# A change to a kernel

A Trainium2 kernel in Tile for eight cores. Each change is traced through the code before it is run; then its result is given, and at the end why.

## The inputs

From the reference program:

~~~python
kernel_name = 'mk_conv_preact_d1_conv_nhwc256_90a124'
_drawn_inputs = setup_float32
def setup_float32(seed: int = 0):
    np.random.seed(seed)
    _w = jnp.asarray
    def _rec_inputs():
        import jax
        import jax.numpy as jnp
        _gk = jax.random.key(0)
        x = -0.0003929 + 0.9999 * jax.random.normal(jax.random.fold_in(_gk, 1), (16, 64, 64, 256), jnp.float32)
        return x
    x = _rec_inputs()
    def _L0_conv_setup():
        import jax, jax.numpy as jnp
        import numpy as np
        B, H, W, C = (16, 64, 64, 256)
        key = jax.random.key(0)
        k1, k2, k3 = jax.random.split(key, 3)
        x = jax.random.normal(k1, (B, H, W, C), dtype=jnp.float32)
        W_qkv = jax.random.normal(k2, (C, 3 * C), dtype=jnp.float32) / np.sqrt(C)
        W_out = jax.random.normal(k3, (C, C), dtype=jnp.float32) / np.sqrt(C)
        b_out = jnp.zeros((C,), dtype=jnp.float32)
        return {'x': x, 'W_qkv': W_qkv, 'W_out': W_out, 'b_out': b_out}
    _L0_conv_all = _L0_conv_setup()
    _L0_conv_in = {k: v for k, v in _L0_conv_all.items() if k in ('W_qkv', 'W_out', 'b_out', )}
    del _L0_conv_all
    return {
        "x": x,
        "L0_conv_W_qkv": _L0_conv_in["W_qkv"],
        "L0_conv_W_out": _L0_conv_in["W_out"],
        "L0_conv_b_out": _L0_conv_in["b_out"],
    }
def setup_float32(seed=0):
    import zlib
    import numpy as np
    out = dict(_drawn_inputs(seed))
    spreads = {'L0_conv_b_out': (0.0, 0.1)}
    factors = {}
    for name, (base, spread) in spreads.items():
        noise = np.random.default_rng([zlib.crc32(name.encode()), seed]).standard_normal(out[name].shape)
        drawn = base * np.exp(spread * noise) if base else spread * noise
        out[name] = jnp.asarray(drawn.astype(out[name].dtype))
    for name, factor in factors.items():
        out[name] = (out[name] * factor).astype(out[name].dtype)
    return out
def setup_inputs():
    return {k: jnp.asarray(v).astype(jnp.bfloat16) for k, v in setup_float32(0).items()}
~~~

## The kernel

This version passes the check below.

~~~python
import re
import ml_dtypes
import numpy as np
from concourse import bass, mybir
from concourse.libnrt import PhysicalAddress, logical_to_physical_core_id
from concourse.replica_groups import get_dma_mask_from_physical
GROUPS = [list(range(8))]
WAVES = [4] * 8
LAND = 6
HALVES = 2
PIECES = tuple((i, i + 1) for i in range(7))
DEPTH = 4
BF = mybir.dt.bfloat16
F32 = mybir.dt.float32
ALU = mybir.AluOpType
ACTF = mybir.ActivationFunctionType
WARM = 15
LO, HI = 1e-20, 1e20
def _order():
    o = []
    text = """d0 warm tr00 tr01 x3 wa x3 sa0 s0 g0 tr10 x2 tr11 x3 d1 h100 bprep0 wb x2 w0 h101 b11 k00 sa1 k01 tr20 s1 g1 t00
        t01 send0 y0 d2 bprep1 w1 tr21 k10 bpreq0 b20 k11 b21 c00 c10 c20 ca0 t10 sa2 s2 g2 c30 t11 fh000 cb0 fh010 fh001
        send1 o000 bprep2 fh011 o001 f01 w2 z000 tr30 o010 k20 o011 z001 bpreq1 tr31 c01 c11 k21 h300 h301 c21 bpreq2 t20 h310 c31
        t21 send2 z010 z011 h311 sa3 ca1 cb1 f10 s3 g3 o10 f11 o11 tr40 bprep3 w3 c02 c12 z10 h400 tr41 h401"""
    last = len(WAVES) - 1
    for i in range(2, last + 1):
        p, n, q, u = i - 1, i + 1, i + 2, i + 3
        text += f" k{n}0" * (n <= last) + f" c0{i}" * (i > 2) + f" h{q}10 h{q}11 sa{q}" * (q <= last) + f" k{n}1" * (n <= last)
        text += f" c1{i}" * (i > 2) + " q" * (i == last) + f" s{q} g{q}" * (q <= last) + f" tr{u}0" * (u <= last)
        text += f" c2{i}" + f" bpreq{n} t{n}0" * (n <= last) + f" c3{i}" + f" t{n}1 send{n}" * (n <= last)
        text += f" h{u}00 h{u}01" * (u <= last) + f" z{p}1 ca{i} cb{i}" + f" bprep{q} w{q}" * (q <= last)
        text += f" f{i}0 o{i}0 f{i}1" + f" tr{u}1" * (u <= last) + f" o{i}1"
        text += f" z{i}0"
    text += f" v z{last}1 end"
    for s in text.split():
        m = re.fullmatch(r"(warm|end|wa|wb|sa|ca|cb|fh|send|bprep|bpreq|tr|c|[ktfodbxwhsgzyqvp])(\d*)", s)
        name, digits = m.groups()
        if name == "c":
            name, digits = "c" + digits[0], digits[1:]
        o.append((name, int(digits)) if name == "x" else (name, *(int(d) for d in digits)))
    return o
ORDER = _order()
def input_shard_spec():
    return {}
def _phys(arm, rank):
    chip0 = arm.logical - arm.logical % 8
    return logical_to_physical_core_id(chip0 + rank, arm.node_id_4, trn_type="TRN2")
def _fallback(tc, xrows, orows, *, ident, gmat, wqkv, wqT, wvo, wqs, bout, ones, ident2):
    nc = tc.nc
    X = mybir.AxisListType.X
    with (
        tc.sbuf_pool(name="fx", bufs=1) as fx,
        tc.sbuf_pool(name="fs", bufs=2) as fs,
        tc.psum_pool(name="fp", bufs=2) as fp,
        tc.psum_pool(name="fT", bufs=1) as fT,
        tc.For_i(0, 16, 1) as b,
    ):
        xt = fx.tile([128, 32, 258], BF, name="fxt")
        xT = fx.tile([128, 2, 4096], BF, name="fxT")
        kT = fx.tile([128, 2, 4096], F32, name="fkT")
        eT = fx.tile([128, 2, 4096], BF, name="feT")
        ex = fx.tile([128, 32, 256], BF, name="fex")
        res = fx.tile([128, 32, 256], BF, name="fres")
        nc.vector.memset(xt[:, :, 255:257], 1.0)
        nc.sync.dma_start(
            out=xt[:, :, 0:256], in_=xrows[bass.ds(b * 4096, 4096), :].rearrange("(p t) c -> p t c", t=32)
        )
        for j in range(32):
            ps = fp.tile([128, 2, 128], BF, name="fa")
            for cc in range(2):
                nc.tensor.transpose(ps[:, cc, :], xt[:, j, cc * 128 : (cc + 1) * 128], ident[:])
            nc.scalar.copy(xT[:, :, j * 128 : (j + 1) * 128], ps[:])
        bs = fs.tile([128, 2, 8, 6], F32, name="fbs")
        st = fs.tile([128, 2, 3], F32, name="fst")
        gst = fs.tile([128, 2, 3], F32, name="fgst")
        a = fs.tile([128, 2], F32, name="fa2")
        for cc in range(2):
            for h in range(8):
                nc.vector.bn_stats(bs[:, cc, h, :], xT[:, cc, h * 512 : (h + 1) * 512])
            nc.vector.bn_aggr(st[:, cc, 0:2], bs[:, cc, :, :].rearrange("p k s -> p (k s)"))
        nc.vector.tensor_tensor(st[:, :, 2], st[:, :, 0], st[:, :, 0], ALU.mult)
        ps = fp.tile([128, 2, 3], F32, name="fb")
        nc.tensor.matmul(
            ps[:].rearrange("p c s -> p (c s)"), lhsT=gmat[:], rhs=st[:].rearrange("p c s -> p (c s)"),
            start=True, stop=True,
        )
        nc.vector.tensor_copy(gst[:], ps[:])
        nc.vector.tensor_tensor(a[:], gst[:, :, 0], gst[:, :, 0], ALU.mult)
        nc.vector.tensor_tensor(a[:], gst[:, :, 2], a[:], ALU.subtract)
        nc.vector.tensor_tensor(a[:], gst[:, :, 1], a[:], ALU.add)
        nc.vector.tensor_scalar(a[:], a[:], 0.0, 1e-5, ALU.max, ALU.add)
        nc.scalar.activation(a[:], a[:], ACTF.Ln)
        nc.scalar.activation(a[:], a[:], ACTF.Exp, scale=-0.5)
        wk = fs.tile([128, 2, 256], BF, name="fwk")
        nm = fs.tile([128, 2], F32, name="fnm")
        mb = fs.tile([128, 2, 2], BF, name="fmb")
        bw = fs.tile([128, 2, 256], F32, name="fbw")
        nc.vector.tensor_scalar(nm[:], gst[:, :, 0], -1.0, None, ALU.mult)
        nc.vector.tensor_copy(mb[:, :, 0], gst[:, :, 0])
        nc.vector.tensor_scalar(mb[:, :, 1], mb[:, :, 0], -1.0, None, ALU.mult)
        for cc in range(2):
            nc.vector.tensor_scalar(wk[:, cc, :], wqkv[:, cc, 256:512], a[:, cc : cc + 1], None, ALU.mult)
            nc.vector.tensor_scalar(bw[:, cc, :], wqs[:], nm[:, cc : cc + 1], a[:, cc : cc + 1], ALU.mult, ALU.mult)
        mx = fs.tile([128, 2, 9], F32, name="fmx")
        for dc in range(2):
            for h in range(8):
                ps = fp.tile([128, 512], F32, name="fb")
                for cc in range(2):
                    nc.tensor.matmul(
                        ps[:], lhsT=wk[:, cc, dc * 128 : (dc + 1) * 128], rhs=xT[:, cc, h * 512 : (h + 1) * 512],
                        start=cc == 0, stop=cc == 1,
                    )
                nc.vector.tensor_copy(kT[:, dc, h * 512 : (h + 1) * 512], ps[:])
                nc.vector.reduce_max(mx[:, dc, h : h + 1], kT[:, dc, h * 512 : (h + 1) * 512], X)
            nc.vector.reduce_max(mx[:, dc, 8:9], mx[:, dc, 0:8], X)
            nc.vector.tensor_scalar(mx[:, dc, 8:9], mx[:, dc, 8:9], -1.0, None, ALU.mult)
            for h in range(8):
                nc.scalar.activation(
                    eT[:, dc, h * 512 : (h + 1) * 512], kT[:, dc, h * 512 : (h + 1) * 512], ACTF.Exp,
                    bias=mx[:, dc, 8:9],
                )
        for j in range(32):
            ps = fp.tile([128, 2, 128], BF, name="fa")
            for dc in range(2):
                nc.tensor.transpose(ps[:, dc, :], eT[:, dc, j * 128 : (j + 1) * 128], ident[:])
            nc.scalar.copy(ex[:, j, :].rearrange("p (d f) -> p d f", d=2), ps[:])
        rc = fs.tile([128, 2], F32, name="frc")
        tn = fs.tile([128, 2, 256], BF, name="ftn")
        for dc in range(2):
            T = fT.tile([128, 257], F32, name=f"fT{dc}")
            for j in range(32):
                nc.tensor.matmul(
                    T[:], lhsT=ex[:, j, dc * 128 : (dc + 1) * 128], rhs=xt[:, j, 0:257], start=j == 0, stop=j == 31
                )
            nc.vector.reciprocal(rc[:, dc : dc + 1], T[:, 256:257])
            nc.vector.tensor_scalar(tn[:, dc, :], T[:, 0:256], rc[:, dc : dc + 1], None, ALU.mult)
        rt = fs.tile([128, 2, 256], BF, name="frt")
        m2 = fs.tile([128, 2, 256], BF, name="fm2")
        bias = fs.tile([128, 256], F32, name="fbias")
        ps = fp.tile([128, 2, 256], F32, name="fb")
        for cc in range(2):
            for dc in range(2):
                nc.tensor.matmul(
                    ps[:, cc, :], lhsT=tn[:, dc, cc * 128 : (cc + 1) * 128], rhs=wqT[:, dc, :],
                    start=dc == 0, stop=dc == 1,
                )
        for cc in range(2):
            nc.vector.scalar_tensor_tensor(rt[:, cc, :], ps[:, cc, :], a[:, cc : cc + 1], bw[:, cc, :], ALU.mult, ALU.add)
        ps = fp.tile([128, 2, 256], F32, name="fb")
        for qc in range(2):
            for cc in range(2):
                nc.tensor.matmul(
                    ps[:, qc, :], lhsT=rt[:, cc, qc * 128 : (qc + 1) * 128], rhs=wvo[:, cc, :],
                    start=cc == 0, stop=cc == 1,
                )
        for qc in range(2):
            nc.vector.scalar_tensor_tensor(
                m2[:, qc, :], ps[:, qc, :], a[:, qc : qc + 1], ident2[:, qc, :], ALU.mult, ALU.add
            )
        ps = fp.tile([128, 256], F32, name="fb")
        nc.tensor.matmul(ps[:], lhsT=ones[0:1, 0:128], rhs=bout[:], start=True, stop=False)
        for i, rhs in ((0, ident2), (1, m2)):
            for qc in range(2):
                nc.tensor.matmul(
                    ps[:], lhsT=mb[:, qc, i : i + 1].to_broadcast([128, 128]), rhs=rhs[:, qc, :],
                    start=False, stop=i == 1 and qc == 1,
                )
        nc.scalar.copy(bias[:], ps[:])
        for j in range(32):
            ps = fp.tile([128, 256], F32, name="fb")
            for cc in range(2):
                nc.tensor.matmul(
                    ps[:], lhsT=xT[:, cc, j * 128 : (j + 1) * 128], rhs=m2[:, cc, :], start=cc == 0, stop=cc == 1
                )
            nc.vector.tensor_tensor(res[:, j, :], ps[:], bias[:], ALU.add)
        nc.sync.dma_start(
            out=orows[bass.ds(b * 4096, 4096), :].rearrange("(p t) c -> p t c", t=32), in_=res[:]
        )
def kernel(tc, ins, outs):
    nc = tc.nc
    x = ins["x"]
    out = outs[0]
    xrows = x.rearrange("b h w c -> (b h w) c")
    orows = out.rearrange("b h w c -> (b h w) c")
    pid = nc.sync.partition_id()
    gs = sorted({g for g in WAVES})
    ident_np = np.eye(128, dtype=np.float32).astype(ml_dtypes.bfloat16)
    g_np = np.kron(np.eye(16), np.ones((8, 8)) / 8.0).astype(np.float32)
    sel_np = np.zeros((8, 48, 4 * len(gs)), np.float32)
    for gi, g in enumerate(gs):
        for p in range(8):
            for r in range(8):
                if r // g == p // g:
                    for s in range(6):
                        sel_np[p, r * 6 + s, gi * 4 + s // 3 * 2 + min(s % 3, 1)] = 1.0 / g
    ident_d = nc.inline_tensor(ident_np, name="ident_c")
    g_d = nc.inline_tensor(g_np, name="gmat_c")
    sel_d = nc.inline_tensor(sel_np.reshape(8 * 48, 4 * len(gs)), name="sel_c")
    waves = []
    b0 = 0
    for g in WAVES:
        waves.append((g, b0, 4096 // g, 8 // g))
        b0 += 8 // g
    assert b0 == 16
    wave_first = []
    n = 0
    for g, b, n_w, nch in waves:
        wave_first.append(n)
        n += nch
    nw = len(waves)
    E = mybir.EngineType
    with tc.sbuf_pool(name="const", bufs=1) as cp:
        ident = cp.tile([128, 128], BF, name="ident")
        gmat = cp.tile([128, 128], F32, name="gmat")
        wqkv = cp.tile([128, 2, 768], BF, name="wqkv")
        wout = cp.tile([128, 2, 256], BF, name="wout")
        sel = cp.tile([48, 4 * len(gs)], F32, name="sel")
        bout = cp.tile([1, 256], BF, name="bout")
        ones = cp.tile([128, 512], BF, name="ones")
        ident2 = cp.tile([128, 2, 256], BF, name="ident2")
        wqT = cp.tile([128, 2, 256], BF, name="wqT")
        wvT = cp.tile([128, 2, 256], BF, name="wvT")
        wvo = cp.tile([128, 2, 256], BF, name="wvo")
        wqs = cp.tile([128, 256], F32, name="wqs")
        flag = cp.tile([1, 1], mybir.dt.int32, name="flag")
        with (
            tc.sbuf_pool(name="big", bufs=1) as bp,
            tc.sbuf_pool(name="xp", bufs=16) as xp,
            tc.sbuf_pool(name="xq", bufs=7) as xq,
            tc.sbuf_pool(name="wp", bufs=2) as wp,
            tc.sbuf_pool(name="ep", bufs=2) as ep,
            tc.sbuf_pool(name="op", bufs=4) as op,
            tc.psum_pool(name="pt", bufs=2) as pt,
            tc.psum_pool(name="pm", bufs=2) as pm,
            tc.psum_pool(name="pT", bufs=1) as pT,
        ):
            stl = [bp.tile([48, 128], F32, name=f"stl{w}") for w in range(nw)]
            tls = [
                bp.tile([128, g - 1, 2, 257], BF, name=f"tl{w}") if g > 1 else None
                for w, (g, b, n_w, nch) in enumerate(waves)
            ]
            lands = [bp.tile([128, 7, 1024], BF, name=f"land{i}") for i in range(LAND)]
            rland = bp.tile([128, 16], F32, name="rland")
            rall = bp.tile([128, 16], F32, name="rall")
            nc.gpsimd.memset(rland[:], 1.0)
            shared = [t[:] for t in (rland, *stl, *(t for t in tls if t is not None), *lands)]
            scratch = nc.dram_tensor("gate_scratch", [nw, 2], BF)
            xn, xT = [], []
            def load_chunk(w, k):
                g, b, n_w, nch = waves[w]
                t = xp.tile([128, 4, 258], BF, name="xn")
                nc.gpsimd.memset(t[:, :, 255:257], 1.0)
                src = xrows[bass.ds(pid * n_w + (b * 4096 + k * 512), 512), :]
                nc.sync.dma_start(out=t[:, :, 0:256], in_=src.rearrange("(p t) c -> p t c", t=4))
                xn.append(t)
            def load(i):
                if i == 0:
                    nc.scalar.dma_start(out=ident[:], in_=ident_d[:, :])
                    nc.scalar.dma_start(out=gmat[:], in_=g_d[:, :])
                    load_chunk(0, 0)
                    load_chunk(0, 1)
                    nc.sync.dma_start(out=wqkv[:], in_=ins["L0_conv_W_qkv"].rearrange("(c p) d -> p c d", p=128))
                    nc.sync.dma_start(out=sel[:], in_=sel_d[bass.ds(pid * 48, 48), :])
                    nc.sync.dma_start(out=wout[:], in_=ins["L0_conv_W_out"].rearrange("(c p) d -> p c d", p=128))
                    load_chunk(1, 0)
                    load_chunk(1, 1)
                    load_chunk(2, 0)
                    load_chunk(2, 1)
                    nc.sync.dma_start(out=bout[:], in_=ins["L0_conv_b_out"].rearrange("(o c) -> o c", o=1))
                    nc.gpsimd.memset(ident2[:], 0.0)
                    for c in range(2):
                        nc.gpsimd.tensor_copy(ident2[:, c, c * 128 : (c + 1) * 128], ident[:])
                else:
                    rest = [(w, k) for w in (range(3, 4) if i == 1 else range(4, nw)) for k in range(waves[w][3])]
                    for w, k in rest:
                        load_chunk(w, k)
            curT = []
            st_w = {}
            def new_T(first=False):
                T = [pT.tile([128, 512], F32, name=f"T{i}") for i in range(2)]
                if not first:
                    curT[:] = T
                    return T
                nc.tensor.matmul(
                    T[0][:, 257:512], lhsT=ones[:, 0:128], rhs=ones[:, 0:255], start=True, stop=True, skip_group_check=True
                )
                curT[:] = T
                return T
            def fill(n):
                for i in range(n):
                    nc.tensor.matmul(
                        curT[0][:, 257:512], lhsT=ones[:, 0:128], rhs=ones[:, 0:255], start=False, stop=True,
                        skip_group_check=True,
                    )
            def warm():
                nc.vector.memset(ones[:], 1.0)
                st_w[0] = {"T": new_T(True)}
                fill(WARM)
            def weights():
                for off, dst in ((0, wqT), (512, wvT)):
                    ps = pt.tile([128, 2, 256], BF, name="ptx")
                    for dc in range(2):
                        for cc in range(2):
                            nc.tensor.transpose(
                                ps[:, dc, cc * 128 : (cc + 1) * 128],
                                wqkv[:, cc, off + dc * 128 : off + (dc + 1) * 128],
                                ident[:],
                            )
                    nc.scalar.copy(dst[:], ps[:])
            def weights_b():
                ps = pt.tile([128, 2, 256], F32, name="ptx")
                for cc in range(2):
                    for ec in range(2):
                        nc.tensor.matmul(
                            ps[:, cc, :], lhsT=wvT[:, ec, cc * 128 : (cc + 1) * 128], rhs=wout[:, ec, :],
                            start=ec == 0, stop=ec == 1,
                        )
                nc.scalar.copy(wvo[:], ps[:])
                ps = pt.tile([128, 2, 256], F32, name="ptx")
                for dc in range(2):
                    nc.tensor.matmul(ps[:, 0, :], lhsT=ones[:, 0:128], rhs=wqT[:, dc, :], start=dc == 0, stop=dc == 1)
                nc.scalar.copy(wqs[:], ps[:, 0, :])
            bss = {}
            def tr(w, k):
                g, b, n_w, nch = waves[w]
                if k == 0:
                    bss[w] = wp.tile([128, 2, nch, 6], F32, name="bs")
                t = xn[wave_first[w] + k]
                tt = xq.tile([128, 2, 512], BF, name="xT")
                xT.append(tt)
                if w == 0:
                    for cc in range(2):
                        ps = pm.tile([128, 512], BF, name="mm") if k else pt.tile([128, 512], BF, name="ptx")
                        for j in range(4):
                            nc.tensor.transpose(
                                ps[:, j * 128 : (j + 1) * 128], t[:, j, cc * 128 : (cc + 1) * 128], ident[:]
                            )
                        nc.vector.bn_stats(bss[w][:, cc, k, :], ps[:])
                        nc.scalar.copy(tt[:, cc, :], ps[:])
                    return
                ps = pt.tile([128, 2, 512], BF, name="ptx")
                for j in range(4):
                    for cc in range(2):
                        nc.tensor.transpose(
                            ps[:, cc, j * 128 : (j + 1) * 128], t[:, j, cc * 128 : (cc + 1) * 128], ident[:]
                        )
                nc.scalar.copy(tt[:], ps[:])
            def bn_half(w, k, cc):
                nc.vector.bn_stats(bss[w][:, cc, k, :], xT[wave_first[w] + k][:, cc, :])
            def bn(w, k):
                tt = xT[wave_first[w] + k]
                for cc in range(2):
                    nc.vector.bn_stats(bss[w][:, cc, k, :], tt[:, cc, :])
            st_ps, st_x = {}, {}
            def stat_aggr(w):
                st = wp.tile([128, 2, 3], F32, name="st")
                for cc in range(2):
                    nc.vector.bn_aggr(st[:, cc, 0:2], bss[w][:, cc, :, :].rearrange("p k s -> p (k s)"))
                nc.vector.tensor_tensor(st[:, :, 2], st[:, :, 0], st[:, :, 0], ALU.mult)
                st_ps[w] = st
            def stat(w):
                st = st_ps[w]
                ps = curT[1][0:6, 260:388] if w not in (0, 2) else pm.tile([6, 128], F32, name="mm")
                nc.tensor.matmul(
                    ps[:], lhsT=st[:].rearrange("p c s -> p (c s)"), rhs=gmat[:], start=True, stop=True, skip_group_check=True
                )
                st_ps[w] = ps
            def stat_send(w):
                ps = st_ps[w]
                stx = wp.tile([6, 128], F32, name="stx")
                st_x[w] = stx
                nc.vector.tensor_copy(stx[:], ps[:])
                inc = cc_.remote_dma_broadcast_einops(
                    stl[w][:], stx[:], remote_sem=sem_st[w], repeat="R p f -> S (R p) f"
                )
                cc_.wait_inc(sem_st[w], inc, acquire=[stl[w][:]])
            def bprep(w):
                gi = gs.index(waves[w][0])
                ps = curT[1][:, 400:404].rearrange("p (c s) -> p c s", c=2) if w else pm.tile([128, 2, 2], F32, name="mm")
                nc.tensor.matmul(
                    ps[:].rearrange("p c s -> p (c s)"), lhsT=stl[w][:], rhs=sel[:, gi * 4 : gi * 4 + 4],
                    start=True, stop=True, skip_group_check=True,
                )
                gst = wp.tile([128, 2, 2], F32, name="gst")
                a = wp.tile([128, 2], F32, name="a")
                nc.vector.tensor_copy(gst[:], ps[:])
                nc.vector.tensor_tensor(a[:], gst[:, :, 0], gst[:, :, 0], ALU.mult)
                nc.vector.tensor_tensor(a[:], ps[:, :, 1], a[:], ALU.subtract)
                nc.vector.tensor_scalar(a[:], a[:], 0.0, 1e-5, ALU.max, ALU.add)
                nc.scalar.activation(a[:], a[:], ACTF.Ln)
                nc.scalar.activation(a[:], a[:], ACTF.Exp, scale=-0.5)
                st_w.setdefault(w, {}).update(gst=gst, a=a)
            def wscale(w):
                a = st_w[w]["a"]
                wk = wp.tile([128, 2, 256], BF, name="wk")
                for cc in range(2):
                    if w > 1:
                        nc.scalar.activation(wk[:, cc, :], wqkv[:, cc, 256:512], ACTF.Copy, scale=a[:, cc : cc + 1])
                    else:
                        nc.vector.tensor_scalar(wk[:, cc, :], wqkv[:, cc, 256:512], a[:, cc : cc + 1], None, ALU.mult)
                st_w[w]["wk"] = wk
            def bprep2(w):
                d = st_w[w]
                mb = wp.tile([128, 2, 2], BF, name="mb")
                bw = wp.tile([128, 2, 256], F32, name="bw")
                nm = wp.tile([128, 2], F32, name="nm")
                for cc in range(2):
                    nc.scalar.activation(nm[:, cc : cc + 1], d["gst"][:, cc, 0:1], ACTF.Copy, scale=d["a"][:, cc : cc + 1])
                nc.scalar.copy(mb[:, 0, :], d["gst"][:, :, 0])
                nc.scalar.activation(mb[:, 1, :], mb[:, 0, :], ACTF.Copy, scale=-1.0)
                for cc in range(2):
                    nc.scalar.activation(bw[:, cc, :], wqs[:], ACTF.Copy, scale=nm[:, cc : cc + 1])
                d.update(mb=mb, bw=bw)
            es = {}
            def kmm(w, k):
                tt, wk = xT[wave_first[w] + k], st_w[w]["wk"]
                kp = pm.tile([128, 4, 256], F32, name="mm")
                for j in range(4):
                    for cc in range(2):
                        nc.tensor.matmul(
                            kp[:, j, :], lhsT=tt[:, cc, j * 128 : (j + 1) * 128], rhs=wk[:, cc, :],
                            start=cc == 0, stop=cc == 1,
                        )
                e = ep.tile([128, 4, 256], BF, name="e")
                nc.scalar.activation(e[:], kp[:], ACTF.Exp)
                es[w, k] = e
            def tmm(w, k):
                nch = waves[w][3]
                if k == 0:
                    if w:
                        st_w[w]["T"] = new_T()
                T, e, t = st_w[w]["T"], es[w, k], xn[wave_first[w] + k]
                for j in range(4):
                    for dc in range(2):
                        nc.tensor.matmul(
                            T[dc][:, 0:257], lhsT=e[:, j, dc * 128 : (dc + 1) * 128], rhs=t[:, j, 0:257],
                            start=k == 0 and j == 0, stop=k == nch - 1 and j == 3,
                            skip_group_check=True,
                        )
            def done_T(w):
                cc_.wait_inc(
                    sem_lt[w], 16, acquire_for_writing=[st_w[w]["tx"][:]], block_collective=True
                )
            def tsend(w):
                g = waves[w][0]
                T, tl = st_w[w]["T"], tls[w]
                if g == 1:
                    return
                tx = wp.tile([128, 2, 257], BF, name="tx")
                nc.vector.tensor_copy(tx[:, 0, :], T[0][:, 0:257])
                nc.scalar.copy(tx[:, 1, :], T[1][:, 0:257])
                for arm in tc.SwitchCoreId([E.Pool], n=256):
                    r = arm.logical % 8
                    base = r - r % g
                    dsts, mask = [], 0xFFFF
                    for d in range(1, g):
                        ph = _phys(arm, base + ((r - base) ^ d))
                        pa = PhysicalAddress.from_phys(ph, node_id=arm.node_id_4)
                        mask &= get_dma_mask_from_physical(arm.pa.phys, ph)
                        dsts.append(bass.Dst(tl[:, d - 1, :, :], rid=pa.rid, pnc=pa.pnc, write_sem=sem_t[w].sem))
                    assert mask == 0xFFFF
                    cc_.remote_dma_fused(
                        [bass.RemoteDMATransfer(dma_engine_mask=mask, src=tx[:], dsts=dsts)], local_sem=sem_lt[w]
                    )
                    if w:
                        done_T(w - 1)
                cc_.wait_inc(sem_t[w], 16 * (g - 1), acquire=[tl[:]])
                st_w[w]["tx"] = tx
            def c0(w):
                d, tl = st_w[w], tls[w]
                dsum = wp.tile([128, 2, 1], F32, name="dsum")
                nc.vector.reduce_sum(
                    dsum[:, :, 0], tl[:, :, :, 256:257].rearrange("p i d o -> p d (i o)"), mybir.AxisListType.X
                )
                nc.vector.tensor_tensor(dsum[:], dsum[:], d["tx"][:, :, 256:257], ALU.add)
                nc.vector.reciprocal(rall[:, 2 * w : 2 * w + 2], dsum[:, :, 0])
            def c1(w):
                g = waves[w][0]
                d = st_w[w]
                tl = tls[w]
                rc = rall[:, 2 * w : 2 * w + 2]
                tn = wp.tile([128, 2, 256], BF, name="tn")
                d["tn"] = tn
                T = pt.tile([128, 2, 256], F32, name="ptx")
                for dc in range(2):
                    for i in range(g):
                        nc.tensor.matmul(
                            T[:, dc, :], lhsT=ident[:], rhs=d["tx"][:, dc, 0:256] if i == 0 else tl[:, i - 1, dc, 0:256],
                            start=i == 0, stop=i == g - 1,
                        )
                for dc in range(2):
                    nc.vector.tensor_scalar(tn[:, dc, :], T[:, dc, :], rc[:, dc : dc + 1], None, ALU.mult)
            def c2(w):
                d = st_w[w]
                ps = pt.tile([128, 2, 256], F32, name="ptx")
                rt = wp.tile([128, 2, 256], BF, name="rt")
                for cc in range(2):
                    for dc in range(2):
                        nc.tensor.matmul(
                            ps[:, cc, :], lhsT=d["tn"][:, dc, cc * 128 : (cc + 1) * 128], rhs=wqT[:, dc, :],
                            start=dc == 0, stop=dc == 1,
                        )
                for cc in range(2):
                    nc.vector.scalar_tensor_tensor(
                        rt[:, cc, :], ps[:, cc, :], d["a"][:, cc : cc + 1], d["bw"][:, cc, :], ALU.mult, ALU.subtract
                    )
                d["rt"] = rt
            def c3(w):
                d = st_w[w]
                ps = pt.tile([128, 2, 256], F32, name="ptx")
                for qc in range(2):
                    for cc in range(2):
                        nc.tensor.matmul(
                            ps[:, qc, :], lhsT=d["rt"][:, cc, qc * 128 : (qc + 1) * 128], rhs=wvo[:, cc, :],
                            start=cc == 0, stop=cc == 1,
                        )
                m2 = wp.tile([128, 2, 256], BF, name="m2")
                for qc in range(2):
                    nc.vector.scalar_tensor_tensor(
                        m2[:, qc, :], ps[:, qc, :], d["a"][:, qc : qc + 1], ident2[:, qc, :], ALU.mult, ALU.add
                    )
                d["m2"] = m2
            def c4a(w):
                d = st_w[w]
                mb = d["mb"]
                ps = pt.tile([128, 256], F32, name="ptx")
                nc.tensor.matmul(ps[:], lhsT=ones[0:1, 0:128], rhs=bout[:], start=True, stop=False)
                for qc in range(2):
                    nc.tensor.matmul(ps[:], lhsT=mb[:, 0, qc : qc + 1].to_broadcast([128, 128]), rhs=ident2[:, qc, :], start=False, stop=False)
                d["bp"] = ps
            def c4b(w):
                d = st_w[w]
                mb, m2, ps = d["mb"], d["m2"], d["bp"]
                for qc in range(2):
                    nc.tensor.matmul(ps[:], lhsT=mb[:, 1, qc : qc + 1].to_broadcast([128, 128]), rhs=m2[:, qc, :], start=False, stop=qc == 1)
                bias = wp.tile([128, 1, 256], F32, name="bias")
                nc.scalar.copy(bias[:, 0, :], ps[:])
                d["bias"] = bias
            def rsend():
                for arm in tc.SwitchCoreId([E.Pool], n=256):
                    r = arm.logical % 8
                    if r == 0:
                        cc_.wait_entry_barrier(synchronizes=[rland[:]])
                        cc_.wait_inc(sem_r, 8, acquire=[rland[:]])
                    elif r == 4:
                        root = _phys(arm, 0)
                        mask = get_dma_mask_from_physical(arm.pa.phys, root)
                        if mask == 0xFFFF:
                            mask = 0xAAAA
                        pa = PhysicalAddress.from_phys(root, node_id=arm.node_id_4)
                        cc_.remote_dma(
                            rland[:], rall[:], remote_sem=sem_r, pid=pa.pnc, routing_id=pa.rid, dma_engine_mask=mask,
                            local_sem=sem_lr,
                        )
            def verify():
                ok = bp.tile([128, 2, 16], F32, name="ok")
                oks = bp.tile([128, 1], F32, name="oks")
                onef = bp.tile([128, 1], F32, name="onef")
                nc.vector.memset(onef[:], 1.0)
                for i, t in enumerate((rall, rland)):
                    nc.vector.tensor_scalar(ok[:, i, :], t[:], HI, None, ALU.is_le)
                    nc.vector.scalar_tensor_tensor(ok[:, i, :], t[:], LO, ok[:, i, :], ALU.is_ge, ALU.mult)
                nc.vector.reduce_sum(oks[:], ok[:].rearrange("p i w -> p (i w)"), mybir.AxisListType.X)
                ps = pt.tile([1, 1], F32, name="ptx")
                nc.tensor.matmul(ps[:], lhsT=oks[:], rhs=onef[:], start=True, stop=True)
                nc.vector.tensor_scalar(flag[:], ps[:], 4095.5, None, ALU.is_lt)
                st_w["flag"] = nc.values_load(flag[0:1, 0:1], min_val=0, max_val=1)
            fps = {}
            mines = []
            def parts(i):
                return 2 if i < HALVES else 1
            def done_o(i):
                cc_.wait_inc(sem_lo[i], 8 * parts(i), acquire_for_writing=[mines[i][:]], block_collective=True)
            def end():
                for arm in tc.SwitchCoreId([E.Pool], n=256):
                    done_T(nw - 1)
                    if arm.logical % 8 == 4:
                        cc_.wait_inc(sem_lr, 8, acquire_for_writing=[rall[:]], block_collective=True)
                    if arm.logical % 8:
                        done_o(14)
                        done_o(15)
            def fin(w, k):
                g, b, n_w, nch = waves[w]
                d = st_w[w]
                tt = xT[wave_first[w] + k]
                fp = pm.tile([128, 4, 256], F32, name="mm")
                for j in range(4):
                    for cc in range(2):
                        nc.tensor.matmul(
                            fp[:, j, :], lhsT=tt[:, cc, j * 128 : (j + 1) * 128], rhs=d["m2"][:, cc, :],
                            start=cc == 0, stop=cc == 1,
                        )
                fps[w, k] = fp
            def fin_half(w, cc, h):
                tt = xT[wave_first[w]]
                if cc == 0:
                    fps[w, 0, h] = pm.tile([128, 2, 256], F32, name="mm")
                for j in (2 * h, 2 * h + 1):
                    nc.tensor.matmul(
                        fps[w, 0, h][:, j % 2, :], lhsT=tt[:, cc, j * 128 : (j + 1) * 128], rhs=st_w[w]["m2"][:, cc, :],
                        start=cc == 0 and j % 2 == 0, stop=cc == 1, skip_group_check=True,
                    )
            def out_chunk(w, k, h=0):
                i = wave_first[w] + k
                nh = parts(i)
                if h == 0:
                    mines.append(op.tile([128, 1024], BF, name="mine"))
                mine, land = mines[i], lands[i % LAND]
                fp = fps[w, k, h][:] if (w, k, h) in fps else fps[w, k][:, h * 4 // nh : (h + 1) * 4 // nh, :]
                n = 1024 // nh
                cols = slice(h * n, (h + 1) * n)
                nc.vector.tensor_tensor(
                    mine[:, cols].rearrange("p (t c) -> p t c", c=256), fp,
                    st_w[w]["bias"][:].to_broadcast([128, 4 // nh, 256]), ALU.add,
                )
                s = sem_o[i] if h == 0 else sem_p[i]
                if i >= LAND:
                    up = cc_.remote_sem_update_broadcast(sem_f[i - LAND], release=[land[:]])
                    cc_.wait_inc(
                        sem_f[i - LAND], up.ins.remote_sem_inc(), acquire_for_writing=[land[:]], block_collective=True
                    )
                for arm in tc.SwitchCoreId([E.Pool], n=256):
                    r = arm.logical % 8
                    if r == 0:
                        cc_.wait_entry_barrier(synchronizes=[land[:, :, cols]])
                        cc_.wait_inc(s, 7 * 8, acquire=[land[:, :, cols]])
                        continue
                    root = _phys(arm, 0)
                    mask = get_dma_mask_from_physical(arm.pa.phys, root)
                    if mask == 0xFFFF:
                        mask = 0x5555 if r % 2 else 0xAAAA
                    pa = PhysicalAddress.from_phys(root, node_id=arm.node_id_4)
                    cc_.remote_dma(
                        land[:, r - 1, cols], mine[:, cols], remote_sem=s, pid=pa.pnc, routing_id=pa.rid,
                        dma_engine_mask=mask, local_sem=sem_lo[i],
                    )
                    if i >= 2:
                        done_o(i - 2)
                if h == nh - 1:
                    with tc.If(pid == 0):
                        paced(
                            nc.sync.dma_start(
                                out=region(w, k)[:, 0:1, :], in_=mine[:].rearrange("p (o f) -> p o f", o=1)
                            )
                        )
            def region(w, k):
                g, b, n_w, nch = waves[w]
                return orows[b * 4096 : b * 4096 + 8 * n_w, :].rearrange(
                    "(r k p t) c -> k p r (t c)", r=8, k=nch, p=128, t=4
                )[k]
            def gate(w):
                nc.sync.dma_start(out=scratch[w : w + 1, :], in_=st_w[w]["tx"][0:1, 0, 0:2])
            stores = []
            def paced(store):
                if len(stores) >= DEPTH:
                    tc.add_manual_dep(
                        store.ins, stores[-DEPTH],
                        mybir.DependencyInfo(mybir.DependencyClass.Sync, mybir.DependencyReason.DATA),
                        reason="bounded store queue",
                    )
                stores.append(store.ins.name)
            def store_land(w, k, h=0):
                i = wave_first[w] + k
                n = 1024 // parts(i)
                cols = slice(h * n, (h + 1) * n)
                with tc.If(pid == 0):
                    for p0, p1 in PIECES[:: parts(i)]:
                        p1 = min(p0 + parts(i), 7)
                        paced(
                            nc.sync.dma_start(
                                out=region(w, k)[:, p0 + 1 : p1 + 1, cols], in_=lands[i % LAND][:, p0:p1, cols]
                            )
                        )
            nc.scalar.preload_act_table_set("natural_log_exp_and_others")
            n_f = 16 - LAND
            with (
                tc.collective(replica_groups=GROUPS, shared_outs=shared, sems=3 * nw + 34 + n_f + 7) as cc_,
                tc.manual_schedule(engines={E.PE, E.DVE, E.Activation, E.Pool, E.SP}),
            ):
                sem_st = cc_.sems[0:nw]
                sem_t = cc_.sems[nw : 2 * nw]
                sem_o = cc_.sems[2 * nw : 2 * nw + 16]
                sem_f = cc_.sems[2 * nw + 16 : 2 * nw + 16 + n_f]
                sem_lo = cc_.sems[2 * nw + 16 + n_f : 2 * nw + 32 + n_f]
                sem_lt = cc_.sems[2 * nw + 32 + n_f : 3 * nw + 32 + n_f]
                sem_r, sem_lr, *sem_p = cc_.sems[3 * nw + 32 + n_f :]
                for name, *args in ORDER:
                    {"d": load, "warm": warm, "tr": tr, "b": bn, "x": fill, "w": wscale, "sa": stat_aggr, "s": stat, "g": stat_send, "wa": weights, "wb": weights_b, "h": bn_half, "bprep": bprep, "bpreq": bprep2,
                     "k": kmm, "t": tmm, "send": tsend, "c0": c0, "c1": c1, "c2": c2, "c3": c3, "ca": c4a, "cb": c4b, "fh": fin_half, "f": fin,
                     "o": out_chunk, "z": store_land, "y": gate, "end": end, "q": rsend, "v": verify}[name](*args)
        with tc.If(st_w["flag"] != 0):
            _fallback(
                tc, xrows, orows, ident=ident, gmat=gmat, wqkv=wqkv, wqT=wqT, wvo=wvo, wqs=wqs, bout=bout, ones=ones,
                ident2=ident2,
            )
~~~

## The check

Each version is built for the chip and then run in the instruction-level simulator with its race detector on. The run must end, and the outputs must be finite and agree with the reference within bounds. A version can fail by a data race, a semaphore race, a deadlock, NaN or inf, wrong values, a read of memory that it has not written, or a refusal by the build. The simulator fills memory that was never written with NaN and refuses most reads of bytes that still belong to an earlier tile. Tile gives a tile its slot at its first write; tiles of one tag take their slots in the order in which the code first writes them, while other ready work may be reordered; a deadlock over slots is found when the kernel is built.

## Change 1, to the kernel above

~~~diff
--- before.py
+++ after.py
@@ -7,7 +7,7 @@
 GROUPS = [list(range(8))]
 WAVES = [4] * 8
 LAND = 6
-HALVES = 2
+HALVES = 3
 PIECES = tuple((i, i + 1) for i in range(7))
 DEPTH = 4
 BF = mybir.dt.bfloat16
@@ -37,7 +37,13 @@
         name, digits = m.groups()
         if name == "c":
             name, digits = "c" + digits[0], digits[1:]
-        o.append((name, int(digits)) if name == "x" else (name, *(int(d) for d in digits)))
+        args = tuple(int(d) for d in digits)
+        if name == "x":
+            args = (int(digits),)
+        if name in ("o", "z") and len(args) == 2 and 2 * args[0] + args[1] < HALVES:
+            o += [(name, *args, 0), (name, *args, 1)]
+        else:
+            o.append((name, *args))
     return o
 ORDER = _order()
 def input_shard_spec():
@@ -634,7 +640,7 @@
                         land[:, r - 1, cols], mine[:, cols], remote_sem=s, pid=pa.pnc, routing_id=pa.rid,
                         dma_engine_mask=mask, local_sem=sem_lo[i],
                     )
-                    if i >= 2:
+                    if i >= 2 and h == 0:
                         done_o(i - 2)
                 if h == nh - 1:
                     with tc.If(pid == 0):
~~~

### Trace

1. The diff, in order.
 - `HALVES = 3`: `parts(i)` becomes 2 for chunk i=2 (w=1, k=0). This touches `mines[2]`, `lands[2]`, `sem_o[2]`, `sem_p[2]`, `sem_lo[2]`, `fps[1,0]` and the stores of `region(1, 0)`.
 - `_order`: builds `args`; an `o` or `z` entry with two arguments and `2*w+k < HALVES` becomes two entries, h=0 and h=1.
 - `out_chunk`: `done_o(i - 2)` is now under `i >= 2 and h == 0`.

2. Which tokens expand? `o000`, `o001`, `o010`, `o011` and the z tokens of wave 0 carry three digits, so `len(args) == 2` skips them. `o10` gives 2 < 3, hence (o,1,0,0),(o,1,0,1). `z10` expands likewise. `o11`, and `z11` from the loop at i=2, give 3 and stay single; `o20` gives 4 and the last, `z71`, gives 15. The `x` tokens still get one integer, and `c02` has become name `c0` with digits `2` before `args` is formed. Every argument list fits its function.

3. Does a semaphore exist for the second half? With nw=8 and n_f=10 the request is 24+34+10+7 = 75. The final slice starts at 24+32+10 = 66 and holds nine; `sem_r` and `sem_lr` take two, so `sem_p` has indices 0 to 6. `sem_p[2]` exists and no other chunk uses it.

4. Chunk 2, h=0. `mines` holds chunks 0 and 1, so the append lands at index 2. Key (1,0,0) is absent from `fps`, since `fh` runs only with w=0; the operand is `fps[1,0][:, 0:2, :]`. With n=512, `cols` is 0:512, viewed as [128,2,256], matching PSUM and the broadcast bias. At h=1 it is `[:, 2:4, :]` into 512:1024. Both halves of the accumulator were completed by `f10`, which precedes `o10`; `f11` takes another `mm` tile afterwards. Everything read has been written.

5. Can h=1 overwrite bytes that h=0 is still sending? The first DMA reads `mine[:, 0:512]` while VectorE writes columns 512:1024 of the same slot: disjoint bytes. The slot itself next serves chunk 6 (four buffers), behind `done_o(2)`, which comes with chunk 4. Its count is `8 * parts(2)` = 16, and two sends of 8 on `sem_lo[2]` supply exactly 16. Only the full total is awaited, so the order in which the two DMAs complete does not matter. That matches the Trainium skill's DMA page, which says DMAs are not ordered against each other and that only a full count shows landed data.

6. Are the earlier waits intact? Chunk 2, h=0 calls `done_o(0)`, needing 16 from the two sends of chunk 0; h=1 skips it through the new condition, so no semaphore is consumed twice. Chunk 3 calls `done_o(1)`, chunk 4 `done_o(2)`, up to chunk 15 calling `done_o(13)`; `end` covers 14 and 15. Each local semaphore is waited for once.

7. Receiving on core 0: seven senders raise `sem_o[2]` by 8 for h=0 and `sem_p[2]` by 8 for h=1, and each wait is 56. Separate semaphores keep a fast sender's second half from filling the first count. Each wait acquires only its own columns. Could this hang? Every sender issues h=0, waits for its own chunk 0 sends, then issues h=1; core 0 waits in the same order. Nothing in chunk 0's delivery depends on chunk 2, so there is no cycle.

8. Stores. `store_land(1,0,h)` walks `PIECES[::2]`: p0 = 0, 2, 4, 6 with p1 = 2, 4, 6, 7, writing ranks 1-2, 3-4, 5-6 and 7, for each column half. Ranks 1 to 7 are covered once in both halves. Rank 0 is stored from `mine` once, at h == nh-1 = 1, after both VectorE writes. `paced` gets eight land stores instead of seven; each dependency still points four stores back, so always to an earlier one.

9. Reuse of `lands[2]`: chunk 8 (`o40`) broadcasts `sem_f[2]` with `release=[land[:]]`, covering both halves' stores. `z10` stands far ahead of `o40`, so both halves' reads are recorded before the release. No tile grows, so space is unchanged.

10. Weighing: no fault has emerged. The riskiest new access is the second send sharing `sem_lo[2]` and the `mine` slot; it is closed by `8 * parts(i)` in `done_o`, with `h == 0` keeping the older wait single. The version is expected to pass.

Verdict before the run: it passes the check (chance of passing: 93 in 100).

### Result

The version passed the check.

## Why change 1 passed

A near version deadlocked:

~~~text
concourse.bass_interp.DeadlockException: Deadlock detected!
 Core 6 deadlocked waiting for Sem177 (DVE_88), sem=101 is_ge 207 in instruction I-14586
 Core 6 deadlocked waiting for Sem143 (collective_42_88), sem=16 is_ge 32 in instruction I-19797
~~~

From that version to this one:

~~~diff
--- before.py
+++ after.py
@@ -641,5 +641,5 @@
                         dma_engine_mask=mask, local_sem=sem_lo[i],
                     )
-                    if i >= 2:
+                    if i >= 2 and h == 0:
                         done_o(i - 2)
                 if h == nh - 1:
~~~

The place most likely to break is the old call `done_o(i - 2)`, because chunk 2 (w=1, k=0) now runs `out_chunk` twice. `if i >= 2 and h == 0:` keeps that call single.

On a sending core only the two sends of chunk 0 raise `sem_lo[0]`, each by 8, so it reaches 16. `done_o(0)` announces `8 * parts(i)` = 16, which matches exactly one call.

The near version has only `if i >= 2:`, so both halves call `done_o(0)`. The announced counts add up to 32, while on a sending core nothing further ever increments the semaphore. The message shows this: "sem=16 is_ge 32" on `collective_42_88`. In the code, `sem_lo` begins at index 2·8+16+10 = 42, so this is likely `sem_lo[0]`; the message does not name it.

Since `done_o` passes `block_collective=True`, the count runs as a real Pool wait that holds the collective's later sends. The other line, on `DVE_88` (101 of 207), is likely a consequence of that stall.

In the kernel before the change only chunks 0 and 1 had two halves, and `i >= 2` kept both from the call. The rule comes from the code's counts, the settled behaviour of `wait_inc` and the message.

On a chip. No chip run of this version is shown, and a pass in the simulator leaves that open.

The trace in hindsight. The forecast was right. Step 6 decided it: chunk 2 calls `done_o(0)` at h=0 only, and the 16 comes from chunk 0's two sends. The near run confirms what the unguarded line would do.

Step 7 is false in one phrase: "core 0 waits in the same order". Core 0's `cc_.wait_inc(s, 7 * 8, ...)` has no `block_collective=True`, so it executes nothing itself; it makes later accesses to the acquired columns wait for 56. Its conclusion of no cycle stands.

The other counts recompute: 75 semaphores, seven entries in `sem_p`, 16 on `sem_lo[2]`, eight land stores. The pass settles, for the checker, the doubts about the halves' stores and the reuse of `lands[2]`.

To carry over. When a change makes a send routine run more often per chunk, recount every blocking wait inside it: a repeated `wait_inc` announces a further total, and each announced total needs its own increments.
